# A change to a kernel

A Trainium2 kernel in raw Bass. Each change is traced through the code before it is run; then its result is given, and at the end why.

## The inputs

From the reference program:

~~~python
kernel_name = 'mk_conv_preact_d4_conv_nchw256_3a5a90'
~~~

The reference program's inputs, by name, type and shape:

~~~text
x: float32 [2, 256, 56, 56]
L0_conv_qkv_w: float32 [768, 256]
L0_conv_qkv_b: float32 [768]
L0_conv_proj_w: float32 [256, 256]
L0_conv_proj_b: float32 [256]
L0_conv_relative_bias: float32 [169, 8]
L1_conv_kernel: float32 [4, 4]
L2_conv_cfc: float32 [256, 2]
L2_conv_theta_w: float32 [128, 256]
L2_conv_theta_b: float32 [128]
L2_conv_phi_w: float32 [128, 256]
L2_conv_phi_b: float32 [128]
L2_conv_g_w: float32 [128, 256]
L2_conv_g_b: float32 [128]
L2_conv_out_w: float32 [256, 128]
L2_conv_out_b: float32 [256]
L3_conv_Wq: float32 [128, 256]
L3_conv_Wk: float32 [128, 256]
L3_conv_Wv: float32 [128, 256]
L3_conv_Wo: float32 [256, 128]
L3_conv_base_w: float32 [1, 1]
L3_conv_spline_w: float32 [1, 1, 8]
L3_conv_spline_scaler: float32 [1, 1]
~~~

## The kernel

This version passes the check below. Parts that the changes do not touch are left out, as marked.

~~~python
from contextlib import ExitStack, contextmanager
import numpy as np
import concourse.bass as bass
from concourse import mybir
F32 = mybir.dt.float32
ALU = mybir.AluOpType
ACT = mybir.ActivationFunctionType
AX = mybir.AxisListType
P = 128
B = 2
HALVES = 2
UNITS = B * HALVES
IMG = 56
L = IMG * IMG
# ... lines 15 to 19 left out
KEYS = WS * WS
HEADS0 = 8
HD0 = 32
TILE = 2 * IMG
# ... lines 24 to 27 left out
COLS = (WS + 1) * WS * WIN
# ... lines 29 to 42 left out
TILES3 = L // QT3
HALF = L // 2
SUB = HALF // 4
KNOT_H = 2.4
KNOT_IN, KNOT_OUT = 1.2, 3.6
# ... lines 48 to 67 left out
def window_mask():
# ... lines 69 to 71 left out
    for t in range(TILES):
        row = 2 * t + p // IMG
        for w in range(WIN):
            place = 2 * t + 50 * (p // IMG) + col - KEYS * w
# ... lines 76 to 104 left out
        def sb(name, shape):
            return ctx.enter_context(nc.sbuf_tensor(name, shape, F32))
# ... lines 107 to 146 left out
def load_and_turn(nc, m, a):
    with ExitStack() as st:
        sem = st.enter_context(signals(nc, "load"))
        wnat = st.enter_context(nc.sbuf_tensor("wnat", [P, W_BLOCKS, P], F32))
        turned = [st.enter_context(nc.psum_tensor(f"turned{i}", [P, 4, P], F32)) for i in range(2)]
        x_loaded, w_loaded, small_loaded = sem("x_loaded"), sem("w_loaded"), sem("small_loaded")
        tables_made, w_turned, w_copied = sem("tables_made"), sem("w_turned"), sem("w_copied")
        with nc.Block() as block:
# ... lines 155 to 189 left out
            def _(pool):
# ... lines 191 to 195 left out
                g3 = m.group[:, :].rearrange("p (g c) -> p g c", c=8)
# ... lines 197 to 218 left out
def group_norm_stats(nc, m, tag):
    with ExitStack() as st:
        sem = st.enter_context(signals(nc, tag))
        sb = lambda name, shape: st.enter_context(nc.sbuf_tensor(name + tag, shape, F32))
# ... lines 223 to 232 left out
        with nc.Block() as block:
            @block.vector
            def _(dve):
# ... lines 236 to 249 left out
                dve.tensor_tensor(e2[:, :, 1], sq[:, :], m.mv[:, :, 1], ALU.add).then_inc(moments, 1)
# ... lines 251 to 257 left out
                dve.tensor_scalar(geps[:, :], gvar[:, :], GN_EPS, None, ALU.add).then_inc(var_ready, 1)
# ... lines 259 to 272 left out
def bias_rows0(nc, m, bias_dram):
    with ExitStack() as st:
        sem = st.enter_context(signals(nc, "bias"))
        rows = [st.enter_context(nc.sbuf_tensor(f"bias_rows{k}", [P, BIAS_ROW], F32)) for k in range(2)]
# ... lines 277 to 279 left out
        with nc.Block() as block:
# ... lines 281 to 287 left out
            def _(pe):
                pe.wait_ge(table, 2)
                for k, (u0, nu) in enumerate(blocks):
                    def place(s):
# ... lines 292 to 296 left out
                    for w in range(WIN):
                        for side in range(2):
                            at = (WS * WIN + w * 6 + 3 * side) * HEADS0
                            mm = pe.matmul(rp[k][0:nu, at:at + 3 * HEADS0], place(36 * side - KEYS * w),
# ... lines 301 to 313 left out
def attention0(nc, m, b, mask_dram, bias_dram):
    scale = float(HD0) ** -0.5
    with ExitStack() as outer:
# ... lines 317 to 321 left out
        project_queries0(nc, m, b, xn, Q, O, qb, scale)
# ... lines 323 to 325 left out
def project_queries0(nc, m, b, xn, Q, O, qb, scale):
    with ExitStack() as st:
# ... lines 328 to 330 left out
        with nc.Block() as block:
            @block.vector
            def _(dve):
                for i in range(HALVES):
                    u = HALVES * b + i
                    dve.tensor_scalar(xn[:, i, :], m.X[:, u, :], m.rstd[:, u:u + 1], m.nbias[:, u:u + 1], ALU.mult, ALU.add).then_inc(normed, 1)
                dve.tensor_scalar(qb[:, :], m.qkvb[:, 0:2], scale, None, ALU.mult).then_inc(qb_ready, 1)
# ... lines 338 to 354 left out
            def _(act):
                act.wait_ge(qb_ready, 1)
                act.wait_ge(cleared, 3)
                for n in range(HALVES * CHUNKS):
# ... lines 359 to 361 left out
                    def place(dst, rows, cols):
                        src = qp[n % 4][:, rows[0] - 8 * k:rows[1] - 8 * k, cols[0]:cols[1]]
                        placed[0] = act.activation(dst, src, ACT.Identity, bias=qb[:, o:o + 1], scale=scale)
# ... lines 365 to 367 left out
                    place(span((r0 - 3) * GRID, r1 - r0, GRID, GRID), (r0, r1), (3, 53))
                    place(span(PAIR0 + 6 * (r0 - 3) + 3, r1 - r0, 6, 3), (r0, r1), (0, 3))
                    place(span(PAIR0 + 6 * (r0 - 2), r1 - r0, 6, 3), (r0, r1), (53, 56))
                    if k == 0:
                        place(span(EXTRA + DX_STEP, 3, DX_STEP, GRID), (0, 3), (3, 53))
                        place(span(CORNER0, 4, 3, 3), (0, 4), (0, 3))
                        place(span(CORNER0 + 12, 4, 3, 3), (0, 4), (53, 56))
                    if k == CHUNKS - 1:
                        place(span(EXTRA + 4 * DX_STEP + BOTTOM_SHIFT, 3, DX_STEP, GRID), (53, 56), (3, 53))
                        place(span(CORNER0 + 24, 4, 3, 3), (52, 56), (0, 3))
                        place(span(CORNER0 + 36, 4, 3, 3), (52, 56), (53, 56))
                    placed[0].then_inc(q_placed, 1)
                act.wait_ge(q_placed, HALVES * CHUNKS)
def row_pairs0(nc, m, b, xn, Q, O, mask_dram, bias_dram):
    with ExitStack() as st:
        sem = st.enter_context(signals(nc, f"a0_{b}"))
        sb = lambda name, shape: st.enter_context(nc.sbuf_tensor(f"{name}_{b}", shape, F32))
        ps = lambda name, shape: st.enter_context(nc.psum_tensor(f"{name}_{b}", shape, F32))
# ... lines 386 to 391 left out
        bias = [sb(f"bias{r}", [TILE, 4, HALVES, COLS]) for r in range(2)]
        A = [sb(f"A{r}", [TILE, 4, HALVES, COLS]) for r in range(2)]
        kvp = [ps(f"kvp{r}", [P, 512]) for r in range(2)]
        scp = ps("scp", [P, 4, 512])
# ... lines 396 to 400 left out
        def ramp(eng, front, back):
            front(eng, 0, 0, 0)
            with eng.Fori(0, (TILES - 2) // 2) as i:
                for k in (1, 2):
                    front(eng, 2 * i + k, k % 2, i + k // 2)
                    back(eng, 2 * i + (k - 1), (k - 1) % 2, i)
            front(eng, TILES - 1, 1, TILES // 2 - 1)
            back(eng, TILES - 2, 0, TILES // 2 - 1)
            back(eng, TILES - 1, 1, TILES // 2 - 1)
        def nothing(eng, t, r, turn):
# ... lines 411 to 415 left out
        with nc.Block() as block:
            @block.sync
            def _(sp):
                def load(eng, t, r, turn):
# ... lines 420 to 426 left out
            def _(act):
                def stage(eng, t, r, turn):
                    eng.wait_ge(kv_made, t + 1)
                    eng.activation(xt[r][:, :, :], xn[:, :, bass.ds(TILE * t, TILE)], ACT.Copy).then_inc(xt_ready, 1)
                    eng.wait_ge(tables_loaded[r], 48 * (turn + 1))
                    eng.wait_ge(scores_added, t + 1)
                    for h in range(4):
                        for f in range(HALVES):
                            dst = bias[r][:, h, f, 0:WS * WS * WIN].rearrange("p (y x w) -> p y x w", y=WS, x=WS)
                            src = rows[r][:, 0:WS * WIN * HEADS0].rearrange("p (y w e) -> p y w e", y=WS, w=WIN)[:, :, :, 4 * f + h]
                            eng.activation(dst, src.unsqueeze(2).to_broadcast([TILE, WS, WS, WIN]), ACT.Copy)
                    for f in range(HALVES):
                        for w in range(WIN):
                            dst = bias[r][:, :, f, WS * WS * WIN:].rearrange("p h (x w) -> p h x w", w=WIN)[:, :, 1:WS, w]
                            at = WS * WIN * HEADS0 + w * 6 * HEADS0
                            src = rows[r][:, at:at + 6 * HEADS0].rearrange("p (s e) -> p e s", e=HEADS0)[:, 4 * f:4 * f + 4, :]
                            last = eng.activation(dst, src, ACT.Copy)
                    last.then_inc(bias_ready, 1)
                act.wait_ge(bias_zeroed, 2)
                ramp(act, stage, nothing)
            @block.gpsimd
            def _(pool):
                def stage(eng, t, r, turn):
                    eng.wait_ge(scores_added, t + 1)
                    for f in range(HALVES):
                        eng.tensor_copy(fixed_cols(qt[r][:, f, :]), block_cols(Q[:, f, :], t)).then_inc(qt_ready, 1)
                def apply_mask(eng, t, r, turn):
                    eng.wait_ge(tables_loaded[r], 48 * (turn + 1))
                    eng.wait_ge(scores_added, t + 3)
                    a = A[r][:, :, :, :].rearrange("p h f c -> p (h f) c")
                    eng.tensor_tensor(a, a, mask[r][:, :].unsqueeze(1).to_broadcast([TILE, 8, COLS]), ALU.mult).then_inc(masked, 1)
                pool.sem_inc(masked, 2)
                for r in range(2):
                    pool.memset(bias[r][:, :, :, WS * WS * WIN:].rearrange("p h f c -> p (h f) c"), 0.0).then_inc(bias_zeroed, 1)
                ramp(pool, stage, apply_mask)
            @block.tensor
            def _(pe):
                def front(eng, t, r, turn):
# ... lines 465 to 477 left out
                    for f in range(HALVES):
                        for h in range(4):
                            rows = slice(HD0 * h, HD0 * (h + 1))
                            mm = eng.matmul(scp[0:TILE, h, f * COLS:(f + 1) * COLS], kt[r][rows, f, :], qt[r][rows, f, :], start=True, stop=True)
                    mm.then_inc(scores_made, 1)
                def back(eng, t, r, turn):
# ... lines 484 to 491 left out
                pe.sem_inc(kv_made, 2)
                ramp(pe, front, back)
            @block.vector
            def _(dve):
                def front(eng, t, r, turn):
                    eng.wait_ge(kv_made, t + 3)
                    for f in range(HALVES):
                        eng.tensor_scalar(kt[r][:, f, :], kvp[r][:, f * TILE:(f + 1) * TILE], m.qkvb[:, 2 + f:3 + f], None, ALU.add).then_inc(kv_ready, 1)
                    eng.tensor_tensor(vt[r][:, :], kvp[r][0:TILE, 2 * TILE:2 * TILE + 2 * P], m.vbias[0:TILE, :], ALU.add).then_inc(kv_ready, 1)
                    eng.wait_ge(scores_made, t + 1)
                    eng.wait_ge(bias_ready, t + 3)
                    eng.tensor_tensor(A[r][:, :, :, :].rearrange("p h f c -> p h (f c)"), scp[0:TILE, :, 0:HALVES * COLS],
                                      bias[r][:, :, :, :].rearrange("p h f c -> p h (f c)"), ALU.add).then_inc(scores_added, 1)
                def back(eng, t, r, turn):
                    eng.wait_ge(o_made, t + 1)
                    eng.wait_ge(o_added, HALVES * (t + 1))
                    for f in range(HALVES):
                        dst = block_cols(O[:, f, :], t)
                        eng.tensor_tensor(dst, dst, fixed_cols(op[:, f * COLS:(f + 1) * COLS]), ALU.add).then_inc(o_added, 1)
                dve.sem_inc(kv_ready, 6)
                dve.sem_inc(scores_added, 2)
                dve.sem_inc(o_added, HALVES)
                dve.sem_inc(bias_ready, 2)
                ramp(dve, front, back)
                dve.wait_ge(o_added, HALVES * (TILES + 1))
def border0(nc, m, b, xn, Q, O):
    with ExitStack() as st:
        sem = st.enter_context(signals(nc, f"a0_{b}"))
        sb = lambda name, shape: st.enter_context(nc.sbuf_tensor(f"{name}_{b}", shape, F32))
        ps = lambda name, shape: st.enter_context(nc.psum_tensor(f"{name}_{b}", shape, F32))
# ... lines 522 to 534 left out
        q_zeroed, eb_made, eb_ready, mask_made, xe_ready, qe_ready, kv_made, kv_ready, s_made, s_masked, a_ready, o_made, o_placed = (
            sem("e_" + n) for n in ("q_zeroed", "eb_made", "eb_ready", "mask_made", "xe_ready", "qe_ready", "kv_made", "kv_ready", "s_made", "s_masked", "a_ready", "o_made", "o_placed"))
# ... lines 537 to 539 left out
        with nc.Block() as block:
            @block.gpsimd
            def _(pool):
# ... lines 543 to 546 left out
                left, right = emask[:, :, 1, :], emask[:, :, 0, :]
                pool.affine_select(out=right, in_=right, compare_op=ALU.is_ge, fill=0.0, base=KEYS - 1, pattern=[[0, HALVES], [0, 3]],
                                   channel_multiplier=-1).then_inc(mask_made, 1)
                pool.affine_select(out=left, in_=left, compare_op=ALU.is_ge, fill=0.0, base=-(IMG - 1), pattern=[[0, HALVES], [0, 3]],
# ... lines 551 to 575 left out
            def _(pe):
# ... lines 577 to 586 left out
                def group(eng, g, n, width, nq, xe_count):
# ... lines 588 to 607 left out
                    mm.then_inc(s_made, 1)
# ... lines 609 to 622 left out
            def _(dve):
# ... lines 624 to 630 left out
                def kv(eng, g, n, width):
                    eng.wait_ge(kv_made, g + 1)
                    for f in range(HALVES):
                        for j, (a, z) in enumerate(k_parts(n * width)):
                            eng.tensor_scalar(ke[:, f, a:z], kp[:, 2 * f + j, 0:z - a], m.qkvb[:, 2 + f:3 + f], None, ALU.add)
                    eng.tensor_tensor(ve[0:width, 0:n, :], vp[0:width, :, :].rearrange("p a (b c) -> p (a b) c", b=2)[:, 0:n, :],
                                      m.vbias[0:width, :].unsqueeze(1).to_broadcast([width, n, HALVES * P]), ALU.add).then_inc(kv_ready, 1)
                with dve.Fori(0, WS) as dy:
                    kv(dve, dy, WS, PAIR_W)
                    dve.wait_ge(s_made, dy + 1)
                    dve.tensor_tensor(ae[:, :, :, :, :].rearrange("p w f h q -> p (w f h) q"),
                                      kp[0:PAIR_W, 0, 0:WS * HALVES * 24].rearrange("p (w q) -> p w q", q=6),
                                      emask[:, 0, :, :].rearrange("p s q -> p (s q)").unsqueeze(1).to_broadcast([PAIR_W, WS * HALVES * 4, 6]),
                                      ALU.mult).then_inc(s_masked, 1)
                    dve.wait_ge(s_masked, dy + 1)
                    by_window = ae[:, :, :, :, :].rearrange("p w f h q -> p w (f h q)")
                    dve.tensor_tensor(by_window, by_window,
                                      ebias[:, :, :, :].rearrange("p f h q -> p (f h q)").unsqueeze(1).to_broadcast([PAIR_W, WS, HALVES * 24]),
                                      ALU.add).then_inc(a_ready, 1)
                kv(dve, WS, 4, KEYS)
                dve.wait_ge(s_made, GROUPS)
                flat = lambda buf: buf[:, :, :, :, :].rearrange("p c f h q -> p (c f h q)")
                dve.tensor_tensor(flat(ca), kp[0:KEYS, 0, 0:384], flat(cbias), ALU.add).then_inc(a_ready, 1)
def project_out0(nc, m, b, O):
    with ExitStack() as st:
# ... lines 656 to 660 left out
        with nc.Block() as block:
# ... lines 662 to 671 left out
            def _(dve):
                for n in range(2 * len(spans)):
# ... lines 674 to 678 left out
                    def add(dst, src):
                        last[0] = dve.scalar_tensor_tensor(dst, src, m.pbias[:, f:f + 1], dst, ALU.add, ALU.add)
                    def grid(at, rows, step, cols):
                        return yp[n % 8][:, at:at + rows * step].rearrange("p (r c) -> p r c", c=step)[:, :, 0:cols]
                    if k < 5:
                        add(img[:, 3 + 10 * k:13 + 10 * k, 3:53], grid(0, 10, GRID, GRID))
                    elif k == 5:
                        add(img[:, 0:3, 3:53], grid(0, 3, DX_STEP, GRID))
                        add(img[:, 53:56, 3:53], grid(3 * DX_STEP + BOTTOM_SHIFT, 3, DX_STEP, GRID))
                    elif k == 6:
                        add(X[:, 3 * IMG + 53:3 * IMG + 53 + 49 * IMG].rearrange("p (r c) -> p r c", c=IMG)[:, :, 0:6], grid(0, 49, 6, 6))
                    else:
                        add(img[:, 0:4, 0:3], grid(0, 4, 3, 3))
                        add(img[:, 0:3, 53:56], grid(12, 3, 3, 3))
                        add(img[:, 53:56, 0:3], grid(27, 3, 3, 3))
                        add(img[:, 52:56, 53:56], grid(36, 4, 3, 3))
                    last[0].then_inc(y_added, 1)
                dve.wait_ge(y_added, 2 * len(spans))
def blur1(nc, m):
# ... lines 698 to 702 left out
    with ExitStack() as st:
# ... lines 704 to 709 left out
        with nc.Block() as block:
# ... lines 711 to 715 left out
            def _(act):
                for u in range(UNITS):
# ... lines 718 to 720 left out
                    act.activation(pad[u % 2][:, PAD:PAD + IMG, PAD:PAD + IMG], m.X[:, u, :].rearrange("p (r c) -> p r c", c=IMG),
                                   ACT.Identity, bias=m.nbias[:, u:u + 1], scale=m.rstd[:, u:u + 1]).then_inc(padded, 1)
# ... lines 723 to 735 left out
            def _(dve):
                for j, (a, b) in enumerate(places[:TAPS_PE]):
                    t = tap(a, b)
                    dve.tensor_scalar(diag[j][:, :], m.ident[:, :], m.fir[:, t:t + 1], None, ALU.mult).then_inc(diag_ready, 1)
                done = 0
                for u in range(UNITS):
                    img = m.X[:, u, :].rearrange("p (r c) -> p r c", c=IMG)
                    dve.wait_ge(padded, u + 1)
                    for a, b in places[TAPS_PE:]:
                        if done:
                            dve.wait_ge(tapped, done)
                        dve.scalar_tensor_tensor(img, pad[u % 2][:, a:a + IMG, b:b + IMG], m.fir[:, tap(a, b):tap(a, b) + 1], img,
                                                 ALU.mult, ALU.add).then_inc(tapped, 1)
                        done += 1
                    dve.wait_ge(tapped, done)
                    for k in range(CHUNKS):
                        dve.wait_ge(pe_summed, CHUNKS * u + k + 1)
                        X = m.X[:, u, CHUNK * k:CHUNK * (k + 1)]
                        dve.tensor_tensor(X, X, sums[k][:, 0:CHUNK], ALU.add).then_inc(added, 1)
                dve.wait_ge(added, CHUNKS * UNITS)
def pipeline(eng, tiles, stages):
    def step(t, k, known):
        for fn, lag in stages:
            if not known or 0 <= k - lag < tiles:
                fn(eng, t - lag, (k - lag) % 2)
    lags = max(lag for _, lag in stages)
    head = lags + lags % 2
    for k in range(head):
        step(k, k, True)
    turns = (tiles - head) // 2
    with eng.Fori(0, turns) as i:
        for k in (head, head + 1):
            step(2 * i + k, k, False)
    for k in range(head + 2 * turns, tiles + lags):
        step(k, k, True)
# ... lines 771 to 785 left out
def channel_gate2(nc, m, gate_scale, gate_bias):
    with ExitStack() as st:
        sb = lambda name: st.enter_context(nc.sbuf_tensor(name, [P, UNITS], F32))
        mean, scaled, std, z, ez, r2, z0 = (sb("cg_" + n) for n in ("mean", "scaled", "std", "z", "ez", "r2", "z0"))
        sem = st.enter_context(signals(nc, "gate"))
# ... lines 791 to 795 left out
        with nc.Block() as block:
            @block.vector
            def _(dve):
# ... lines 799 to 803 left out
                link(dve.tensor_tensor(mean[:, :], m.mv[:, :, 0], m.rstd[:, :], ALU.mult))
                link(dve.tensor_tensor(mean[:, :], mean[:, :], m.nbias[:, :], ALU.add))
                link(dve.tensor_tensor(r2[:, :], m.rstd[:, :], m.rstd[:, :], ALU.mult))
                link(dve.tensor_tensor(scaled[:, :], m.mv[:, :, 1], r2[:, :], ALU.mult))
                dve.tensor_scalar(scaled[:, :], scaled[:, :], float(L) / (L - 1), 1e-5, ALU.mult, ALU.add).then_inc(var_ready, 1)
                link(dve.tensor_tensor(units(z0), units(mean), both(0), ALU.mult))
                dve.wait_ge(std_ready, 1)
                link(dve.tensor_tensor(units(z), units(std), both(1), ALU.mult))
                dve.tensor_tensor(z[:, :], z[:, :], z0[:, :], ALU.add).then_inc(z_ready, 1)
                dve.wait_ge(exp_ready, 1)
                link(dve.tensor_scalar(ez[:, :], ez[:, :], 1.0, None, ALU.add))
                link(dve.reciprocal(z0[:, :], ez[:, :]))
                link(dve.tensor_tensor(gate_scale[:, :], m.rstd[:, :], z0[:, :], ALU.mult))
                link(dve.tensor_tensor(gate_bias[:, :], m.nbias[:, :], z0[:, :], ALU.mult))
            @block.scalar
            def _(act):
# ... lines 820 to 822 left out
                act.activation(ez[:, :], z[:, :], ACT.Exp, scale=-1.0).then_inc(exp_ready, 1)
def project2(nc, m, b, s, theta, phi, gT, gate_scale, gate_bias):
    with ExitStack() as st:
# ... lines 826 to 829 left out
        with nc.Block() as block:
            @block.vector
            def _(dve):
                for f in range(HALVES):
                    u = HALVES * b + f
                    dve.tensor_scalar(s[:, f, :], m.X[:, u, :], gate_scale[:, u:u + 1], gate_bias[:, u:u + 1], ALU.mult, ALU.add).then_inc(gated, 1)
                for k in range(CHUNKS):
                    dve.wait_ge(made, 3 * k + 3)
                    dve.tensor_tensor(gT[:, 4 * k:4 * k + 4, :], pp[(3 * k + 2) % 8][0:TILE, :].rearrange("p (j c) -> p j c", j=4),
                                      m.gbias[0:TILE, :].unsqueeze(1).to_broadcast([TILE, 4, P]), ALU.add).then_inc(kept_v, 1)
                dve.wait_ge(kept_v, CHUNKS)
            @block.scalar
            def _(act):
                for k in range(CHUNKS):
                    for j, dst in enumerate((theta, phi)):
                        act.wait_ge(made, 3 * k + j + 1)
                        act.activation(dst[:, CHUNK * k:CHUNK * (k + 1)], pp[(3 * k + j) % 8][:, 0:CHUNK], ACT.Identity, bias=m.bias2[:, j:j + 1]).then_inc(kept_a, 1)
# ... lines 847 to 870 left out
def softmax2(nc, m, b, theta, phi, gT, nl):
    SUB2 = L // 8
    with ExitStack() as st:
        sem = st.enter_context(signals(nc, f"a2_{b}"))
        sb = lambda name, shape: st.enter_context(nc.sbuf_tensor(f"a2_{name}_{b}", shape, F32))
        ps = lambda name, shape: st.enter_context(nc.psum_tensor(f"a2_{name}_{b}", shape, F32))
# ... lines 877 to 885 left out
        scp = [ps(f"scores{i}", [TILE, 2, 512]) for i in range(2)]
# ... lines 887 to 889 left out
        q_ready, s_made, s_copied, max_step, max_ready, exp_done, turned, copied_v, copied_a, pv_done, inv_ready, o_normed, o_turned, o_placed = (
            sem(n) for n in ("q_ready", "s_made", "s_copied", "max_step", "max_ready", "exp_done", "turned", "copied_v", "copied_a", "pv_done", "inv_ready", "o_normed", "o_turned", "o_placed"))
# ... lines 892 to 900 left out
        with nc.Block() as block:
            @block.gpsimd
            def _(pool):
                def stage_q(eng, t, r):
                    eng.wait_ge(s_made, 4 * (t + 1))
                    eng.tensor_copy(q[r][:, :], theta[:, bass.ds(TILE * t, TILE)]).then_inc(q_ready, 1)
                pipeline(pool, TILES, [(stage_q, 0)])
            @block.tensor
            def _(pe):
                def scores(eng, t, r):
                    eng.wait_ge(q_ready, t + 1)
                    for g in range(4):
                        eng.wait_ge(s_copied, 4 * t + g + 1)
                        for j in range(2):
                            at = SUB2 * (2 * g + j)
                            mm = eng.matmul(scp[g % 2][:, j, 0:SUB2], q[r][:, :], phi[:, at:at + SUB2], start=True, stop=True)
                        mm.then_inc(s_made, 1)
# ... lines 918 to 938 left out
                pe.sem_inc(s_made, 8)
                pe.sem_inc(turned, 14)
                pe.sem_inc(pv_done, 7)
                pe.sem_inc(o_turned, 2)
                pipeline(pe, TILES, [(scores, 0), (turn_out, 2), (values, 1)])
            @block.vector
            def _(dve):
                def row_max(eng, t, r):
                    eng.wait_ge(turned, 7 * (t + 1))
                    for g in range(4):
                        eng.wait_ge(s_made, 4 * t + g + 9)
                        eng.tensor_scalar(prob[r][:, 2 * SUB2 * g:2 * SUB2 * (g + 1)].rearrange("p (j c) -> p j c", j=2), scp[g % 2][:, :, 0:SUB2],
                                          1.0, None, ALU.mult, ALU.max, accum_out=gmax[r][:, g:g + 1]).then_inc(s_copied, 1)
# ... lines 952 to 954 left out
                    eng.tensor_scalar(nmax[r][:, :], rmax[r][:, :], -1.0, None, ALU.mult).then_inc(max_ready, 1)
                def normalise(eng, t, r):
# ... lines 957 to 962 left out
                    eng.tensor_scalar(o[r][:, :], op[:, :], rinv[r][:, :], None, ALU.mult).then_inc(o_normed, 1)
                dve.sem_inc(s_copied, 2)
                dve.sem_inc(copied_v, 4)
                dve.sem_inc(o_normed, 1)
                pipeline(dve, TILES, [(row_max, 0), (normalise, 1)])
            @block.scalar
            def _(act):
                def copies(eng, t, r):
                    for c in (1, 3, 5):
                        copy_chunk(eng, eng.copy, t, r, c, copied_a)
# ... lines 973 to 975 left out
                def exponent(eng, t, r):
                    eng.wait_ge(max_ready, t + 1)
                    eng.activation(prob[r][:, :], prob[r][:, :], ACT.Exp, bias=nmax[r][:, :], accum_out=rsum[r][:, :]).then_inc(exp_done, 1)
                act.sem_inc(copied_a, 3)
                act.sem_inc(o_placed, 1)
                pipeline(act, TILES, [(copies, 1), (place_out, 2), (exponent, 0)])
                act.wait_ge(o_placed, TILES + 1)
def project_out2(nc, m, b, s, nl):
    with ExitStack() as st:
# ... lines 985 to 987 left out
        with nc.Block() as block:
# ... lines 989 to 996 left out
            def _(dve):
                for f in range(HALVES):
                    X = m.X[:, HALVES * b + f, :]
                    dve.tensor_tensor(X, X, s[:, f, :], ALU.add).then_inc(with_s, 1)
                for n in range(HALVES * CHUNKS):
# ... lines 1002 to 1005 left out
                    dve.scalar_tensor_tensor(X, yp[n % 8][:, 0:CHUNK], m.bias2[:, 2 + f:3 + f], X, ALU.add, ALU.add).then_inc(added, 1)
                dve.wait_ge(added, HALVES * CHUNKS)
VW = 2 * HD3
def attention3(nc, m):
    with ExitStack() as outer:
# ... lines 1011 to 1014 left out
        k.half_base = keep("half_base", [P, 1])
# ... lines 1016 to 1030 left out
def spline_constants3(nc, m, k):
    c = k.c
    with ExitStack() as st:
# ... lines 1034 to 1037 left out
        with nc.Block() as block:
            @block.vector
            def _(dve):
# ... lines 1041 to 1045 left out
                link(dve.tensor_scalar(scaled[:, :], m.coef[:, :], m.scaler[:, :], None, ALU.mult))
                link(dve.tensor_tensor(prod[:, :, :], m.smat[:, :, :], scaled[:, :].unsqueeze(1).to_broadcast([P, 8, 8]), ALU.mult))
                link(dve.tensor_reduce(c[:, :], prod[:, :, :], AX.X, ALU.add))
                link(dve.tensor_scalar(k.half_base[:, :], m.basew[:, :], 0.5, None, ALU.mult))
                link(dve.tensor_tensor(k.linear[:, :], c[:, 2:3], k.half_base[:, :], ALU.add))
                for j in range(2):
                    link(dve.tensor_scalar(k.steps[j][:, :], m.ident[:, :], c[:, 5 + j:6 + j], None, ALU.mult))
# ... lines 1053 to 1063 left out
def project3(nc, m, b, k3):
    scale = 1.0 / float(np.sqrt(HD3))
    with ExitStack() as st:
        sb = lambda name, shape: st.enter_context(nc.sbuf_tensor(f"{name}_{b}", shape, F32))
# ... lines 1068 to 1074 left out
        with nc.Block() as block:
# ... lines 1076 to 1091 left out
            def _(dve):
                for f in range(HALVES):
                    u = HALVES * b + f
                    dve.tensor_scalar(xn[:, f, :], m.X[:, u, :], m.rstd[:, u:u + 1], m.nbias[:, u:u + 1], ALU.mult, ALU.add).then_inc(normed, 1)
# ... lines 1096 to 1101 left out
            def _(act):
                for k in range(CHUNKS):
                    for j, dst in enumerate((Q, K)):
                        act.wait_ge(made, 3 * k + j + 1)
                        act.activation(dst[:, CHUNK * k:CHUNK * (k + 1)], pp[(3 * k + j) % 8][:, 0:CHUNK], ACT.Copy, scale=(scale, 1.0)[j]).then_inc(kept_a, 1)
# ... lines 1107 to 1130 left out
def kan_attention3(nc, m, b, pair, k3, QO):
    QUART = L // 4
    c, half_base, linear, steps = k3.c, k3.half_base, k3.linear, k3.steps
    with ExitStack() as st:
        tag = f"{b}{pair}"
        sem = st.enter_context(signals(nc, "a3_" + tag))
        sb = lambda name, shape: st.enter_context(nc.sbuf_tensor(f"a3_{name}_{tag}", shape, F32))
        ps = lambda name, shape: st.enter_context(nc.psum_tensor(f"a3_{name}_{tag}", shape, F32))
        K = sb("K", [P, L])
        V = sb("V", [TILE, TILES, 2, VW])
        q = [sb(f"q{r}", [P, QT3]) for r in range(2)]
# ... lines 1142 to 1148 stand in the diff
        gmax = [sb(f"gmax{r}", [P, 4]) for r in range(2)]
        rmax = [sb(f"rmax{r}", [P, 1]) for r in range(2)]
        nmax = [sb(f"nmax{r}", [P, 1]) for r in range(2)]
        scp = ps("scores", [P, 2, 512])
        up = ps("right_sides", [P, 2, 512])
        fp = ps("kan", [P, 2, 512])
        tp = ps("turned", [TILE, 4, P])
        op = ps("weighed", [P, 512])
        S, U, F = scp[:, :, 0:SUB], up[:, :, 0:SUB], fp[:, :, 0:SUB]
        banked = lambda ap: ap.rearrange("p (j c) -> p j c", j=2)
        part = lambda r, g: prob[r][:, QUART * g:QUART * (g + 1)]
        (loaded, q_ready, s_made, clipped, v_ready, s_ready, cubed, line_made, inner_made, tanh_made, with_tanh, based, left_added,
         right_made, right_gated, all_added, max_found, max_ready, exp_done, turned, copied, weighed, placed, waits_met_v, waits_met_p) = (
            sem(n) for n in ("loaded", "q_ready", "s_made", "clipped", "v_ready", "s_ready", "cubed", "line_made", "inner_made",
                             "tanh_made", "with_tanh", "based", "left_added", "right_made", "right_gated", "all_added", "max_found",
                             "max_ready", "exp_done", "turned", "copied", "weighed", "placed", "waits_met_v", "waits_met_p"))
        with nc.Block() as block:
# ... lines 1166 to 1168 left out
                for half in range(2):
                    sp.dma_start(K[VW * half:VW * (half + 1), :], k3.k_dram[pair_rows, :]).then_inc(loaded, 16)
                    sp.dma_start(QO[VW * half:VW * (half + 1), :], k3.q_dram[pair_rows, :]).then_inc(loaded, 16)
                sp.dma_start(V[:, :, :, :].rearrange("p j h c -> p j (h c)"), k3.v_dram[:, :, 2 * VW * pair:2 * VW * (pair + 1)]).then_inc(loaded, 16)
                sp.wait_ge(loaded, 80)
            @block.gpsimd
            def _(pool):
# ... lines 1176 to 1205 stand in the diff
            def _(pe):
                def scores(g):
# ... lines 1208 to 1214 stand in the diff
                                rows = slice(VW * j + HD3 * h, VW * j + HD3 * (h + 1))
                                mm = eng.matmul(scp[QT3 * h:QT3 * (h + 1), j, 0:SUB], q[r][rows, :], K[rows, at:at + SUB], start=True, stop=True)
                        mm.then_inc(s_made, 1)
                    return stage
                def right_side(g):
                    def stage(eng, t, r):
# ... lines 1221 to 1227 stand in the diff
                    return stage
                def turn(ch):
                    last = min(4 * TILE * (ch + 1) - 1, L - 1) // QUART
                    def stage(eng, t, r):
                        eng.wait_ge(exp_done, 4 * t + last + 9)
                        eng.wait_ge(copied, 7 * t + ch + 1)
                        for j in range(4):
                            at = TILE * (4 * ch + j)
                            mm = eng.transpose(tp[:, j, :], prob[r][:, at:at + TILE], m.ident[:, :])
                        mm.then_inc(turned, 1)
                    return stage
                def weigh(ch):
                    def stage(eng, t, r):
                        if ch == 0:
                            eng.wait_ge(placed, t + 1)
                        eng.wait_ge(copied, 7 * t + ch + 2)
                        for j in range(4):
                            k = 4 * ch + j
                            for h in range(2):
                                mm = eng.matmul(op[VW * h:VW * (h + 1), 0:QT3], V[:, k, h, :], probT[(r + ch) % 2][:, j, QT3 * h:QT3 * (h + 1)],
                                                start=(k == 0), stop=(k == TILES - 1))
                        mm.then_inc(weighed, 1)
                    return stage
                pe.sem_inc(s_made, 8)
                pe.sem_inc(right_made, 4)
# ... lines 1253 to 1262 stand in the diff
                    def stage(eng, t, r):
                        eng.wait_ge(right_made, 4 * t + g + 5)
# ... lines 1265 to 1288 stand in the diff
                            eng.wait_ge(left_added, 2 * n + 9)
                        eng.scalar_tensor_tensor(F, banked((s1, s2)[j][g][:, :]), c[:, 3 + j:4 + j], F, ALU.mult, ALU.add).then_inc(left_added, 1)
                    return stage
                def add_right(g):
                    def stage(eng, t, r):
                        n = 4 * t + g
                        eng.wait_ge(right_gated, n + 2)
                        eng.wait_ge(left_added, 2 * n + 10)
                        f = banked(part(r, g))
                        eng.sem_inc(waits_met_v, 1)
                        eng.tensor_tensor_reduce(out=f, in0=F, in1=f, scale=1.0, scalar=-3.0e38, op0=ALU.add, op1=ALU.max,
                                                 accum_out=gmax[r][:, g:g + 1]).then_inc(all_added, 1)
                    return stage
                def row_max(eng, t, r):
                    eng.wait_ge(all_added, 4 * t + 5)
                    eng.tensor_reduce(rmax[r][:, :], gmax[r][:, :], AX.X, ALU.max).then_inc(max_found, 1)
# ... lines 1305 to 1320 stand in the diff
            def _(act):
# ... lines 1322 to 1353 stand in the diff
                        eng.wait_ge(turned, 7 * t + ch + 15)
                        eng.wait_ge(weighed, 7 * t + ch + 1)
                        eng.copy(probT[(r + ch) % 2][:, :, :], tp[:, :, :]).then_inc(copied, 1)
                    return stage
                def place(eng, t, r):
                    eng.wait_ge(weighed, 7 * t + 9)
                    eng.copy(QO[:, bass.ds(QT3 * t, QT3)], op[:, 0:QT3]).then_inc(placed, 1)
                def exponent(g):
                    def stage(eng, t, r):
                        eng.wait_ge(max_ready, t + 1)
                        eng.activation(part(r, g), part(r, g), ACT.Exp, bias=nmax[r][:, :]).then_inc(exp_done, 1)
                    return stage
                act.sem_inc(v_ready, 3)
# ... lines 1367 to 1376 stand in the diff
    with ExitStack() as st:
        tag = f"{b}{pair}"
        sb = lambda name, shape: st.enter_context(nc.sbuf_tensor(f"f3_{name}_{tag}", shape, F32))
        sums, rinv = sb("sums", [TILE, 2, SPREAD]), sb("rinv", [TILE, 2, SPREAD])
        R = sb("R", [P, L])
        yp = [st.enter_context(nc.psum_tensor(f"y3p{i}_{tag}", [P, 512], F32)) for i in range(8)]
        sem = st.enter_context(signals(nc, f"f3_{tag}"))
        taken, spread, inverted, kept, given, normed, made, added = (
            sem(n) for n in ("taken", "spread", "inverted", "kept", "given", "normed", "made", "added"))
        with nc.Block() as block:
# ... lines 1387 to 1407 left out
            def _(dve):
# ... lines 1409 to 1411 left out
                for k in range(CHUNKS):
                    cols = slice(CHUNK * k, CHUNK * (k + 1))
                    dve.tensor_tensor(QO[:, cols], QO[:, cols], R[:, cols], ALU.mult).then_inc(normed, 1)
                for n in range(HALVES * CHUNKS):
# ... lines 1416 to 1418 left out
                    dve.tensor_tensor(X, X, yp[n % 8][:, 0:CHUNK], ALU.add).then_inc(added, 1)
# ... lines 1420 to 1440 left out
~~~

## The check

Each version is built for the chip and then run in the instruction-level simulator with its race detector on. The run must end, and the outputs must be finite and agree with the reference within bounds. A version can fail by a data race, a semaphore race, a deadlock, NaN or inf, wrong values, a read of memory that it has not written, or a refusal by the build. The simulator fills memory that was never written with NaN and refuses most reads of bytes that still belong to an earlier tile. The race detector takes semaphore waits and drains, with what follows from them, as order. Queue order serves between TensorE's matmuls and transposes, except in the row-tile case below; on another engine it does not order a compute instruction's write after an earlier compute instruction's read, whatever the distance. It also counts as data races, when nothing orders them, two engines on one PSUM bank and 32-partition quadrant, reads included; two matmuls from different row tiles of one tiling mode into one bank and quadrant; and two Pool instructions in which different Q7 cores both read or both write the same 16 partitions, the cores being counted from each operand's start partition. A wait on an engine's compute instruction covers its earlier compute instructions. Most reads of SBUF or PSUM bytes last written under another tensor's name are refused, padding included.

## Change 1, to the kernel above

~~~diff
--- before.py
+++ after.py
@@ -1142,7 +1142,9 @@
         prob = [sb(f"prob{r}", [P, L]) for r in range(2)]
         probT = [sb(f"probT{r}", [TILE, 4, P]) for r in range(2)]
         x = [sb(f"x{g}", [P, QUART]) for g in range(4)]
-        a, v1, v2 = sb("a", [P, QUART]), sb("v1", [P, QUART]), sb("v2", [P, QUART])
+        a = sb("a", [P, QUART])
+        v1 = [sb(f"v1{g}", [P, QUART]) for g in range(2)]
+        v2 = [sb(f"v2{g}", [P, QUART]) for g in range(2)]
         s1 = [sb(f"s1{g}", [P, QUART]) for g in range(4)]
         s2 = [sb(f"s2{g}", [P, QUART]) for g in range(4)]
         inner = [sb(f"inner{g}", [P, QUART]) for g in range(2)]
@@ -1176,30 +1178,34 @@
                 def stage_q(eng, t, r):
                     eng.wait_ge(s_made, 4 * t + 4)
                     eng.tensor_copy(q[r][:, :], QO[:, bass.ds(QT3 * t, QT3)]).then_inc(q_ready, 1)
-                def inner_part(g):
-                    def stage(eng, t, r):
-                        n, y = 4 * t + g, inner[g % 2][:, :]
-                        eng.wait_ge(clipped, n + 2)
-                        eng.wait_ge(with_tanh, n + 1)
+                def line(g):
+                    def stage(eng, t, r):
+                        n = 4 * t + g
+                        eng.wait_ge(clipped, 2 * n + 4)
+                        eng.wait_ge(with_tanh, n + 2)
                         eng.sem_inc(waits_met_p, 1)
-                        eng.tensor_scalar(y, x[g][:, :], c[:, 0:1], c[:, 1:2], ALU.mult, ALU.add).then_inc(line_made, 1)
-                        eng.wait_ge(line_made, n + 1)
+                        eng.tensor_scalar(inner[g % 2][:, :], x[g][:, :], c[:, 0:1], c[:, 1:2], ALU.mult, ALU.add).then_inc(line_made, 1)
+                    return stage
+                def square(g):
+                    def stage(eng, t, r):
+                        y = inner[g % 2][:, :]
+                        eng.wait_ge(line_made, 4 * t + g + 1)
                         eng.tensor_tensor(y, y, x[g][:, :], ALU.mult).then_inc(inner_made, 1)
                     return stage
                 def cube(g, j):
                     def stage(eng, t, r):
-                        n, s, v = 4 * t + g, (s1, s2)[j][g][:, :], (v1, v2)[j][:, :]
+                        n, s, v = 4 * t + g, (s1, s2)[j][g][:, :], (v1, v2)[j][g % 2][:, :]
                         eng.wait_ge(s_ready, 2 * n + j + 1)
                         eng.tensor_tensor(s, s, v, ALU.mult).then_inc(cubed, 1)
                     return stage
-                pool.sem_inc(cubed, 2)
+                pool.sem_inc(cubed, 4)
                 pool.wait_ge(loaded, 80)
                 order = []
                 for g in range(4):
-                    g1, l1 = (g - 1) % 4, int(g < 1)
+                    (g1, l1), (g2, l2) = (((g - back) % 4, int(g < back)) for back in (1, 2))
                     if g == 3:
                         order.append((stage_q, -1))
-                    order += [(cube(g1, 1), l1), (inner_part(g1), l1), (cube(g, 0), 0)]
+                    order += [(line(g2), l2), (cube(g1, 0), l1), (square(g2), l2), (cube(g1, 1), l1)]
                 pool.tensor_copy(q[0][:, :], QO[:, 0:QT3]).then_inc(q_ready, 1)
                 pipeline(pool, TILES3, order)
             @block.tensor
@@ -1208,7 +1214,8 @@
                     def stage(eng, t, r):
                         if g == 0:
                             eng.wait_ge(q_ready, t + 1)
-                        eng.wait_ge(clipped, 4 * t + g + 1)
+                        eng.wait_ge(clipped, 8 * t + 2 * g + 2)
+                        eng.wait_ge(with_tanh, 4 * t + g + 1)
                         for j in range(2):
                             at = QUART * g + SUB * j
                             for h in range(2):
@@ -1221,7 +1228,7 @@
                         n = 4 * t + g
                         eng.wait_ge(right_gated, n + 1)
                         for i, cubes in enumerate((s1, s2)):
-                            eng.wait_ge(cubed, 2 * n + i + 3)
+                            eng.wait_ge(cubed, 2 * n + i + 5)
                             for j in range(2):
                                 mm = eng.matmul(up[:, j, 0:SUB], steps[i][:, :], cubes[g][:, SUB * j:SUB * (j + 1)], start=(i == 0), stop=(i == 1))
                         mm.then_inc(right_made, 1)
@@ -1253,10 +1260,10 @@
                 pe.sem_inc(turned, 14)
                 pe.sem_inc(weighed, 2)
                 pe.wait_ge(loaded, 80)
-                pipeline(pe, TILES3, [(weigh(6), 3), (right_side(2), 1), (scores(0), 0), (turn(1), 2),
-                                      (weigh(0), 2), (turn(2), 2), (right_side(3), 1), (scores(1), 0), (weigh(1), 2), (turn(3), 2),
-                                      (weigh(2), 2), (turn(4), 2), (right_side(0), 0), (scores(2), 0), (weigh(3), 2), (turn(5), 2),
-                                      (weigh(4), 2), (turn(6), 2), (right_side(1), 0), (scores(3), 0), (weigh(5), 2), (turn(0), 1)])
+                pipeline(pe, TILES3, [(scores(0), 0), (weigh(6), 3), (right_side(2), 1), (turn(1), 2),
+                                      (scores(1), 0), (weigh(0), 2), (turn(2), 2), (right_side(3), 1), (weigh(1), 2), (turn(3), 2),
+                                      (scores(2), 0), (weigh(2), 2), (turn(4), 2), (right_side(0), 0), (weigh(3), 2), (turn(5), 2),
+                                      (scores(3), 0), (weigh(4), 2), (turn(6), 2), (right_side(1), 0), (weigh(5), 2), (turn(0), 1)])
             @block.vector
             def _(dve):
                 def gate(g):
@@ -1265,24 +1272,30 @@
                         eng.wait_ge(turned, 7 * t + min(2 * g + 2, 7))
                         eng.scalar_tensor_tensor(banked(part(r, g)), banked(x[g][:, :]), 0.0, U, ALU.is_gt, ALU.mult).then_inc(right_gated, 1)
                     return stage
-                def clip(g):
-                    def stage(eng, t, r):
-                        eng.wait_ge(s_made, 4 * t + g + 9)
-                        eng.tensor_scalar(banked(x[g][:, :]), S, 6.0, -6.0, ALU.min, ALU.max).then_inc(clipped, 1)
-                    return stage
-                def base(g):
+                def clip(g, j):
+                    def stage(eng, t, r):
+                        if j == 0:
+                            eng.wait_ge(s_made, 4 * t + g + 9)
+                        eng.tensor_scalar(x[g][:, SUB * j:SUB * (j + 1)], scp[:, j, 0:SUB], 6.0, -6.0, ALU.min, ALU.max).then_inc(clipped, 1)
+                    return stage
+                def add_tanh(g):
                     def stage(eng, t, r):
                         n = 4 * t + g
+                        eng.wait_ge(all_added, n + 1)
                         eng.wait_ge(tanh_made, n + 1)
                         eng.wait_ge(inner_made, n + 1)
-                        eng.scalar_tensor_tensor(F, F, half_base[:, :], banked(inner[g % 2][:, :]), ALU.mult, ALU.add).then_inc(with_tanh, 1)
-                        eng.wait_ge(with_tanh, n + 3)
+                        eng.scalar_tensor_tensor(F, S, half_base[:, :], banked(inner[g % 2][:, :]), ALU.mult, ALU.add).then_inc(with_tanh, 1)
+                    return stage
+                def times_x(g):
+                    def stage(eng, t, r):
+                        n = 4 * t + g
+                        eng.wait_ge(with_tanh, n + 4)
                         eng.scalar_tensor_tensor(F, F, linear[:, :], banked(x[g][:, :]), ALU.add, ALU.mult).then_inc(based, 1)
                     return stage
                 def left(g, j):
                     def stage(eng, t, r):
                         n = 4 * t + g
-                        eng.wait_ge(cubed, 2 * n + j + 3)
+                        eng.wait_ge(cubed, 2 * n + j + 5)
                         if j == 0:
                             eng.wait_ge(based, n + 1)
                         else:
@@ -1305,16 +1318,17 @@
                     eng.wait_ge(max_found, t + 1)
                     eng.wait_ge(exp_done, 4 * t + 4)
                     eng.tensor_scalar(nmax[r][:, :], rmax[r][:, :], -1.0, None, ALU.mult).then_inc(max_ready, 1)
-                dve.sem_inc(clipped, 1)
-                dve.sem_inc(with_tanh, 2)
+                dve.sem_inc(clipped, 2)
+                dve.sem_inc(with_tanh, 3)
                 dve.sem_inc(left_added, 8)
                 dve.sem_inc(right_gated, 1)
                 dve.sem_inc(all_added, 1)
                 order = []
                 for g in range(4):
-                    g2, l2 = (g - 2) % 4, int(g < 2)
-                    order += [(gate(g2), l2), (clip(g), 0), (base(g2), l2), (left(g2, 0), l2), (left(g2, 1), l2), (add_right(g2), l2)]
-                    if g == 1:
+                    (g2, l2), (g3, l3) = (((g - back) % 4, int(g < back)) for back in (2, 3))
+                    order += [(add_tanh(g3), l3), (times_x(g3), l3), (left(g3, 0), l3), (clip(g, 0), 0), (left(g3, 1), l3),
+                              (clip(g, 1), 0), (add_right(g3), l3), (gate(g2), l2)]
+                    if g == 2:
                         order.append((row_max, 1))
                 pipeline(dve, TILES3, order)
             @block.scalar
@@ -1322,32 +1336,30 @@
                 def tanh(g):
                     def stage(eng, t, r):
                         n = 4 * t + g
-                        eng.wait_ge(clipped, n + 2)
-                        eng.wait_ge(all_added, n + 1)
-                        eng.activation(F, banked(x[g][:, :]), ACT.Tanh, scale=0.5).then_inc(tanh_made, 1)
-                    return stage
-                def first_knot(g):
+                        eng.wait_ge(clipped, 2 * n + 8 if not isinstance(t, int) else min(2 * n + 8, 8 * TILES3 + 2))
+                        eng.activation(S, banked(x[g][:, :]), ACT.Tanh, scale=0.5).then_inc(tanh_made, 1)
+                    return stage
+                def magnitude(g):
                     def stage(eng, t, r):
                         n = 4 * t + g
-                        eng.wait_ge(clipped, n + 2)
+                        eng.wait_ge(clipped, 2 * n + 4)
                         eng.wait_ge(v_ready, 3 * n + 3)
                         eng.activation(a[:, :], x[g][:, :], ACT.Abs).then_inc(v_ready, 1)
+                    return stage
+                def beyond(g, j):
+                    def stage(eng, t, r):
+                        n = 4 * t + g
                         eng.wait_ge(v_ready, 3 * n + 4)
-                        eng.wait_ge(cubed, 2 * n + 1)
-                        eng.activation(v1[:, :], a[:, :], ACT.Relu, bias=-KNOT_IN).then_inc(v_ready, 1)
-                        eng.wait_ge(v_ready, 3 * n + 5)
-                        eng.wait_ge(left_added, 2 * n + 1)
+                        eng.wait_ge(cubed, 2 * n + 1 + j)
+                        eng.activation((v1, v2)[j][g % 2][:, :], a[:, :], ACT.Relu, bias=(-KNOT_IN, -KNOT_OUT)[j]).then_inc(v_ready, 1)
+                    return stage
+                def squared(g, j):
+                    def stage(eng, t, r):
+                        n = 4 * t + g
+                        eng.wait_ge(v_ready, 3 * n + 5 + j)
+                        eng.wait_ge(left_added, 2 * n + 1 + j)
                         eng.wait_ge(right_made, n + 1)
-                        eng.activation(s1[g][:, :], v1[:, :], ACT.Square).then_inc(s_ready, 1)
-                    return stage
-                def second_knot(g):
-                    def stage(eng, t, r):
-                        n = 4 * t + g
-                        eng.wait_ge(cubed, 2 * n + 2)
-                        eng.activation(v2[:, :], a[:, :], ACT.Relu, bias=-KNOT_OUT).then_inc(v_ready, 1)
-                        eng.wait_ge(v_ready, 3 * n + 6)
-                        eng.wait_ge(left_added, 2 * n + 2)
-                        eng.activation(s2[g][:, :], v2[:, :], ACT.Square).then_inc(s_ready, 1)
+                        eng.activation((s1, s2)[j][g][:, :], (v1, v2)[j][g % 2][:, :], ACT.Square).then_inc(s_ready, 1)
                     return stage
                 def copies(ch):
                     def stage(eng, t, r):
@@ -1367,10 +1379,12 @@
                 act.sem_inc(exp_done, 8)
                 act.sem_inc(copied, 1)
                 act.sem_inc(placed, 1)
-                pipeline(act, TILES3, [(tanh(2), 1), (copies(1), 2), (first_knot(0), 0), (exponent(2), 2), (copies(2), 2), (second_knot(0), 0),
-                                       (tanh(3), 1), (copies(3), 2), (first_knot(1), 0), (exponent(3), 2), (copies(4), 2), (second_knot(1), 0),
-                                       (tanh(0), 0), (copies(5), 2), (first_knot(2), 0), (exponent(0), 1), (copies(6), 2), (second_knot(2), 0),
-                                       (tanh(1), 0), (copies(0), 1), (first_knot(3), 0), (exponent(1), 1), (place, 2), (second_knot(3), 0)])
+                order = []
+                for g, early, e, late in ((0, (copies(0), 2), (exponent(1), 2), (place, 3)), (1, (copies(1), 2), (exponent(2), 2), (copies(2), 2)),
+                                          (2, (copies(3), 2), (exponent(3), 2), (copies(4), 2)), (3, (copies(5), 2), (exponent(0), 1), (copies(6), 2))):
+                    order += [(tanh((g - 2) % 4), int(g < 2)), (magnitude(g), 0), early, (beyond(g, 0), 0), e, (beyond(g, 1), 0),
+                              (squared(g, 0), 0), late, (squared(g, 1), 0)]
+                pipeline(act, TILES3, order)
                 act.wait_ge(placed, TILES3 + 1)
 def finish_pair3(nc, m, b, pair, k3, QO):
     SPREAD = L // TILE
~~~

### Trace

1. Diff, hunk by hunk.
- Buffers: `v1`, `v2` become pairs `[P, QUART]`; `a` stays single.
- Pool: `inner_part` splits into `line` and `square`; `cube` uses `v[g % 2]`; `cubed` starts at 4; new order.
- PE: `scores` waits on `clipped` and `with_tanh`; `right_side` waits on `cubed` with +5; new stage order.
- DVE: `clip` goes by bank; `base` splits into `add_tanh` (reads S, writes F) and `times_x`; starts are `clipped` 2 and `with_tanh` 3; new order with lags 2 and 3 blocks.
- ACT: `tanh` writes S (`scp` banks) instead of F, with a capped wait; the knot stages split into `magnitude`, `beyond`, `squared`; new order, `place` at lag 3.

2. Numbers. L=3136, QUART=784, SUB=392. Since `scp[QT3 * h:QT3 * (h + 1)]` fills P with two heads, QT3=64 and TILES3=49, so n=4t+g runs 0..195. In block N the engines run:
- PE: scores(N), later right_side(N-2).
- DVE: add_tanh, times_x, left(.,0) of N-3, clip(N,0), left(N-3,1), clip(N,1), add_right(N-3), gate(N-2).
- ACT: tanh(N-2), magnitude(N), beyond(N,0), beyond(N,1), squared(N,0), squared(N,1), with copies and exponents between.
- Pool: line(N-2), cube(N-1,0), square(N-2), cube(N-1,1).

3. Values after a stage: clip(n,1) gives `clipped` 2n+4; add_tanh(n) gives `with_tanh` n+4; cube(n,j) gives `cubed` 2n+j+5; left(n,j) gives 2n+j+9; beyond(n,1) gives `v_ready` 3n+6; right_side(n) gives n+5; add_right(n) gives n+2.

4. Are the doubled `v` buffers safe? beyond(n,j) waits `cubed` 2n+1+j, which is cube(n-2,j), and that cube waited for squared(n-2,j). Both readers of the slot are finished. `a`: magnitude(n) waits 3n+3, which is beyond(n-1,1). `s1`/`s2`: squared(n,j) waits left(n-4,j) and right_side(n-4). Closed. The growth is 6272 bytes a partition; the total cannot be formed because `m` is left out.

5. `inner[g % 2]`: line(n) waits `with_tanh` n+2, which is add_tanh(n-2), the last reader. square waits `line_made` n+1, and add_tanh waits `inner_made` n+1. Closed.

6. `x[g]`: clip(N) overwrites what n=N-4 used. It waits scores(N), which waited clip(N-1,1), covering DVE's earlier gate(N-4) and times_x(N-4). scores(N) also waited add_tanh(N-3), hence tanh(N-3), which stands in ACT block N-1 after magnitude(N-4). Pool's square(N-3) covers its earlier readers. Closed.

7. F: add_tanh(n) waits `all_added` n+1, which is add_right(n-1). times_x waits n+4, left(.,0) waits `based`, left(.,1) waits left(.,0). add_tanh has one PSUM input, S, and `inner` from SBUF, which is legal under the Trainium skill's page "PSUM — Partial Sum Buffer".

8. Deadlock? Step k, middle. PE scores(4k) needs add_tanh(4k-3), first in DVE block 4k. That needs tanh(4k-3) in ACT block 4k-1, gated by clip(4k-1), and square(4k-3) in Pool block 4k-1; both lie earlier. turn(1) at lag 2 needs exponent(1) in ACT block 4k, behind tanh(4k-2), gated by clip(4k) and so by scores(4k), which now precedes turn(1) in PE. turn(3) needs copies(2) in ACT block 4k+1, behind tanh(4k-1), gated by scores(4k+1), again earlier. turn(0) at lag 1 needs exponent(0) after row_max, placed after add_right(4k-1) in DVE block 4k+2. weigh(0) waits `placed` for tile k-3, placed in ACT block 4k. No cycle appears.

9. S now has two uses: scores(N), clip(N), tanh(N-2), add_tanh(N-2), scores(N+1). What keeps tanh(n) from overwriting S before add_tanh(n-1) has read it? tanh waits `clipped` 2n+8, clip(n+2,1). clip(n+2) waits scores(n+2), and scores(n+2) waits `with_tanh` n+3, which is add_tanh(n-1). So the protection passes through scores(n+2).
- First: tanh(0) waits 8, clip(2). scores(3) waits `with_tanh` 4, add_tanh(0). Good.
- Middle: tanh(100) waits 208, clip(102); scores(102) waited 103, add_tanh(99). Good.
- tanh(193) waits 394, clip(195); scores(195) waited 196, add_tanh(192). Good.

10. Last trips. The cap is `min(2 * n + 8, 8 * TILES3 + 2)` = 394. For n=194 the wanted 396 becomes 394, which is clip(195,1). There is no scores(196), so the chain reaches only add_tanh(192). The required order is after add_tanh(193), with `with_tanh` at 197; tanh has no wait on `with_tanh` or `all_added` any more.

11. Does another wait on ACT before tanh(194) supply it? tanh(194) opens ACT block 196; add_tanh(193) opens DVE block 196, after clip(195,1). ACT block 195 waits:
- magnitude(195): `clipped` 394, DVE block 195.
- beyond(195,j): `cubed` 391 and 392, cube(193,j), whose Pool block contains line(192), waiting only add_tanh(190).
- squared(195,j): left(191,j) and right_side(191).
- exponent(0) of tile 47: row_max after DVE block 194.
- copies(5) and copies(6) of tile 46: turn(46,5) and turn(46,6). PE ahead of turn(46,6) has scores(195), reaching add_tanh(192), and ahead of both right_side(192), reaching gate(191) and cube(192,1).
None reaches DVE block 196.

12. In the other direction, add_tanh(193) waits `tanh_made` 194, which is tanh(193), `inner_made` 194 and `all_added` 194. Nothing orders its read of `scp` against the write by tanh(194). That is VectorE reading and ScalarE writing the same two PSUM banks and all quadrants, unordered. tanh(195) in ACT block 197 has the same gap against add_tanh(194): copies(0), exponent(1) of tile 47 and place of tile 46 stand between, and none waits on late DVE work. These steps use integer t in the Python tail, so the cap applies; within the Fori tanh reaches n=189 at most, uncapped.

13. Weighing. The steady state orders S soundly and no cycle was found. At the tail, `scores` drops out and the capped `clipped` wait no longer implies that the earlier add_tanh has read S. The missing order exists on every schedule, even if ACT's intervening work lets DVE usually read in time, leaving the values right. The forecast is a data race on `scp` between add_tanh(193) and tanh(194) in the last tile.

Verdict before the run: it fails with a data race (chance of passing: 7 in 100).

### Result

The version failed with a data race.

~~~text
PsumBankConflict: PSUM bank conflict (core 0): DVE READ(a3_scores_00) and the earlier Activation WRITE(a3_scores_00) both use PSUM bank 0, partitions 0-31, and nothing orders them: the earlier instruction is Activation instruction #3253 and engine DVE is only synchronized with Activation instructions through #3246.
Prior Instruction I-9311 : ACT Activation wait:S[clipped_a3_00]>=394 out=[dt.float32@a3_scores_00_set:[[1024, 128], [512, 2], [1, 392]]] in=[dt.float32@a3_x2_00_set:[[784, 128], [1, 784]], 0, 0.5, 0] func=ActivationFunctionType.Tanh  update:S[tanh_made_a3_00]++1
Current Instruction I-8278 : DVE TensorScalarPtr wait:S[inner_made_a3_00]>=194 out=[dt.float32@a3_kan_00_set:[[1024, 128], [512, 2], [1, 392]]] in=[dt.float32@a3_scores_00_set:[[1024, 128], [512, 2], [1, 392]], dt.float32@half_base_set:[[1, 128], [1, 1]], dt.float32@a3_inner1_00_set:[[784, 128], [1, 784]]] op0=AluOpType.mult reverse0=False op1=AluOpType.add reverse1=False apply_transpose=False is_tensor_scalar_addr=False is_scalar_tensor_tensor=True is_tensor_tensor_scan=False negate_second_output=False  update:S[with_tanh_a3_00]++1
~~~

## Trying a fix

Steps 9 to 12 found this. I-9311, waiting `clipped` 394, is tanh(194); I-8278, waiting `inner_made` 194, is add_tanh(193), sharing bank 0 of `scores`. The capped wait exposed it. The tanh needs a direct wait for the previous add_tanh: `with_tanh` n + 3, covering tanh(195) too.

~~~diff
--- before.py
+++ after.py
@@ -1338,4 +1338,5 @@
                         n = 4 * t + g
                         eng.wait_ge(clipped, 2 * n + 8 if not isinstance(t, int) else min(2 * n + 8, 8 * TILES3 + 2))
+                        eng.wait_ge(with_tanh, n + 3)
                         eng.activation(S, banked(x[g][:, :]), ACT.Tanh, scale=0.5).then_inc(tanh_made, 1)
                     return stage
~~~

tanh(194) and tanh(195) now wait for add_tanh(193) and add_tanh(194), at counts 197 and 198. tanh(0) needs 3, the starting count, and earlier turns already had the order through scores(n+2). add_tanh(n-1) needs only tanh(n-1), square(n-1) and add_right(n-2), so no cycle appears. The next increment follows tanh(n), so the wait brings no semaphore race. No space is added; a later hidden fault is the main risk. Chance of passing: 91 in 100.

The patched version passed the check.

The pass confirms that the direct wait closes the pair, and nothing hidden showed; the patched version was not run on a chip. The patch cures the fault. Up to n=193 its wait asks for order that `scores` already gave, so no overlap and no part of the change is lost. "needs only" in the forecast is false: add_tanh(n-1) also stands behind clip(n+1,1) and gate(n-1) in DVE's queue.

## Why change 1 failed

The deciding rule is the checker's: two engines on one PSUM bank and 32-partition quadrant must be ordered, reads included. The Trainium skill's page "PSUM — Partial Sum Buffer" makes the same overlap a `PSUM_COLLISION` with wrong reads. An early tanh(194) would also replace unread values, so a chip is exposed if the timing meets it.

Before the change `tanh` wrote F behind `eng.wait_ge(all_added, n + 1)`, so it never wrote S.

The trace in hindsight. Step 10 decided it, with step 11 excluding other routes; both hold. The first run settles that no deadlock and no other reported fault came before the pair. Step 12's second gap, tanh(195) against add_tanh(194), is not named by the message; the patched version closes it with the wait for 198. The SBUF total that step 4 left open rested on left-out lines; the build accepted it.

To carry over. When a buffer's reuse is protected only through a later stage of a software pipeline, check the last iterations, where that stage no longer runs and a capped wait proves less than the uncapped one.
